# A change to a kernel

A Trainium2 kernel in Tile for eight cores. Each change is traced through the code before it is run; then its result is given, and at the end why.

## The inputs

From the reference program:

~~~python
kernel_name = 'mk_sandwich_d1_jaxref_r8_9905da'
_drawn_inputs = setup_float32
def setup_float32(seed: int=0):
    np.random.seed(seed)
    _w = jnp.asarray
    def _L0_attn_setup():
        import jax, jax.numpy as jnp
        import numpy as np
        B, N, D = (8, 256, 128)
        key = jax.random.key(0)
        k1, k2, k3, k4 = jax.random.split(key, 4)
        data = jax.random.normal(k1, (B, N, D), dtype=jnp.float32)
        W1 = jax.random.normal(k2, (1, D), dtype=jnp.float32) * 0.02
        b1 = jnp.zeros((D,), dtype=jnp.float32)
        W2 = jax.random.normal(k3, (2 * D, D), dtype=jnp.float32) * 0.02
        return {'data': data, 'W1': W1, 'b1': b1, 'W2': W2}
    _L0_attn_in = _L0_attn_setup()
    def _L0_ffn_setup():
        import jax, jax.numpy as jnp
        import numpy as np
        D_IN, D_HID = (128, 512)
        def _ternary(key, shape):
            return jax.random.randint(key, shape, -1, 2).astype(jnp.float32)
        def _tlin(x, w, s):
            return jnp.einsum('bsi,oi->bso', x, w) * s
        key = jax.random.key(0)
        ks = jax.random.split(key, 12)
        inv = lambda fan: 1.0 / np.sqrt(fan).astype(np.float32)
        return {'x': jax.random.normal(ks[0], (4, 256, D_IN), dtype=jnp.float32), 'w1_w': _ternary(ks[1], (D_HID, D_IN)), 'w1_s': jax.random.uniform(ks[2], (D_HID,), dtype=jnp.float32) * inv(D_IN), 'w2_w': _ternary(ks[3], (D_HID, D_IN)), 'w2_s': jax.random.uniform(ks[4], (D_HID,), dtype=jnp.float32) * inv(D_IN), 'h1_w': _ternary(ks[5], (D_HID, D_HID)), 'h1_s': jax.random.uniform(ks[6], (D_HID,), dtype=jnp.float32) * inv(D_HID), 'h2_w': _ternary(ks[7], (D_HID, D_HID)), 'h2_s': jax.random.uniform(ks[8], (D_HID,), dtype=jnp.float32) * inv(D_HID), 'w3_w': _ternary(ks[9], (D_IN, D_HID)), 'w3_s': jax.random.uniform(ks[10], (D_IN,), dtype=jnp.float32) * inv(D_HID)}
    _L0_ffn_in = _L0_ffn_setup()
    _d = {'L0_attn_data': _L0_attn_in['data'], 'L0_attn_W1': _L0_attn_in['W1'], 'L0_attn_b1': _L0_attn_in['b1'], 'L0_attn_W2': _L0_attn_in['W2'], 'L0_ffn_w1_w': _L0_ffn_in['w1_w'], 'L0_ffn_w1_s': _L0_ffn_in['w1_s'], 'L0_ffn_w2_w': _L0_ffn_in['w2_w'], 'L0_ffn_w2_s': _L0_ffn_in['w2_s'], 'L0_ffn_h1_w': _L0_ffn_in['h1_w'], 'L0_ffn_h1_s': _L0_ffn_in['h1_s'], 'L0_ffn_h2_w': _L0_ffn_in['h2_w'], 'L0_ffn_h2_s': _L0_ffn_in['h2_s'], 'L0_ffn_w3_w': _L0_ffn_in['w3_w'], 'L0_ffn_w3_s': _L0_ffn_in['w3_s']}
    _x0 = _d['L0_attn_data']
    _d['L0_attn_data'] = jax.random.normal(jax.random.fold_in(jax.random.key(0), 1), (2, 1024, 128), dtype=_x0.dtype)
    del _x0
    return _d
def setup_float32(seed=0):
    import zlib
    import numpy as np
    out = dict(_drawn_inputs(seed))
    spreads = {'L0_attn_b1': (0.0, 0.269)}
    factors = {}
    for name, (base, spread) in spreads.items():
        noise = np.random.default_rng([zlib.crc32(name.encode()), seed]).standard_normal(out[name].shape)
        drawn = base * np.exp(spread * noise) if base else spread * noise
        out[name] = jnp.asarray(drawn.astype(out[name].dtype))
    for name, factor in factors.items():
        out[name] = (out[name] * factor).astype(out[name].dtype)
    return out
def setup_inputs():
    return {k: jnp.asarray(v).astype(jnp.bfloat16) for k, v in setup_float32(0).items()}
~~~

## The kernel

This version passes the check below.

~~~python
import concourse.bass as bass
from concourse import mybir
BF = mybir.dt.bfloat16
F32 = mybir.dt.float32
ACT = mybir.ActivationFunctionType
OP = mybir.AluOpType
ET = mybir.EngineType
def input_shard_spec():
    return {"L0_attn_data": ("core_a", None, None)}
def kernel(tc, ins, outs):
    nc = tc.nc
    out = outs[0]
    data = ins["L0_attn_data"]
    with (
        tc.sbuf_pool(name="sb", bufs=1) as sb,
        tc.psum_pool(name="pt", bufs=2) as pt,
        tc.psum_pool(name="pm", bufs=6) as pm,
    ):
        def T(shape, dt, name):
            return sb.tile(shape, dt, name=name)
        xa = T([128, 4, 2, 128], BF, "xa")
        xsrc = data[0].rearrange("(q p u) d -> p q u d", q=4, u=2)
        nc.sync.dma_start(out=xa[:], in_=xsrc)
        sraw = T([128, 4, 4], BF, "sraw")
        for i, n in enumerate(("w1", "w2", "h1", "h2")):
            nc.scalar.dma_start(out=sraw[:, i, :], in_=ins["L0_ffn_%s_s" % n].rearrange("(p j) -> p j", j=4))
        nat = {}
        for n in ("w1", "w2", "h1", "h2"):
            nat[n] = T([128, 4, 128 if n[0] == "w" else 512], BF, "nat_" + n)
        def wload(n):
            nc.sync.dma_start(out=nat[n][:], in_=ins["L0_ffn_%s_w" % n].rearrange("(p j) i -> p j i", j=4))
        wload("w1")
        wload("w2")
        w1rep = T([128, 128], BF, "w1rep")
        nc.sync.dma_start(out=w1rep[:], in_=ins["L0_attn_W1"][0:1, :].broadcast_to([128, 128]))
        b1b = T([128, 1], BF, "b1b")
        nc.sync.dma_start(out=b1b[:], in_=ins["L0_attn_b1"].rearrange("(p o) -> p o", o=1))
        s3 = T([128, 1], BF, "s3")
        nc.sync.dma_start(out=s3[:], in_=ins["L0_ffn_w3_s"].rearrange("(p o) -> p o", o=1))
        W2 = T([128, 2, 128], BF, "W2")
        nc.sync.dma_start(out=W2[:], in_=ins["L0_attn_W2"].rearrange("(h d) e -> d h e", h=2))
        wload("h1")
        wload("h2")
        w3n = T([128, 512], BF, "w3n")
        nc.sync.dma_start(out=w3n[:], in_=ins["L0_ffn_w3_w"][:, :])
        nc.scalar.preload_act_table_set("natural_log_exp_and_others")
        warm = T([128, 128], BF, "warm")
        nc.vector.memset(warm[:], 0.0)
        ident = T([128, 128], BF, "ident")
        nc.gpsimd.memset(ident[:], 1.0)
        nc.gpsimd.affine_select(
            out=ident[:], in_=ident[:], pattern=[[-1, 128]], compare_op=OP.is_equal,
            fill=0.0, base=0, channel_multiplier=1,
        )
        cen = T([128, 128], BF, "cen")
        nc.gpsimd.tensor_scalar(cen[:], ident[:], 1.0 / 128, None, OP.subtract)
        eps = T([128, 1], F32, "eps")
        nc.vector.memset(eps[:], 1e-5)
        nhalf = T([128, 1], F32, "nhalf")
        nc.vector.memset(nhalf[:], -0.5)
        pid = nc.vector.partition_id()
        g = pid % 4
        pw = pm.tile([128, 512], F32, name="pm")
        for i in range(24):
            nc.tensor.matmul(pw[:, :128], warm[:], warm[:], start=True, stop=True)
        xo = T([128, 2, 128], BF, "xo")
        nc.vector.tensor_copy(xo[:], xa[:, bass.ds(g, 1), :, :].rearrange("p q u d -> p (q u) d"))
        po = pt.tile([128, 2, 128], BF, name="pt")
        for t in range(2):
            nc.tensor.transpose(po[:, t, :], xo[:, t, :], ident[:])
        xoT = T([128, 256], BF, "xoT")
        nc.scalar.copy(xoT[:], po[:].rearrange("p t d -> p (t d)"))
        pc = pm.tile([128, 256], F32, name="pm")
        nc.tensor.matmul(pc[:], cen[:], xoT[:], start=True, stop=True)
        xcT = T([128, 256], BF, "xcT")
        nc.scalar.copy(xcT[:], pc[:])
        xT = T([128, 8, 128], BF, "xT")
        px = pt.tile([128, 8, 128], BF, name="pt")
        for m in range(8):
            nc.tensor.transpose(px[:, m, :], xa[:, m // 2, m % 2, :], ident[:])
        nc.scalar.copy(xT[:, 0:4, :], px[:, 0:4, :])
        nc.scalar.copy(xT[:, 4:8, :], px[:, 4:8, :])
        st = T([128, 8, 6], F32, "st")
        for m in range(8):
            nc.vector.bn_stats(out=st[:, m, :], in_=xa[:, m // 2, m % 2, :])
        dm = T([128, 8], F32, "dm")
        M2 = T([128, 8], F32, "M2")
        M2s = T([128, 8], F32, "M2s")
        nc.vector.tensor_tensor(dm[:], st[:, :, 1], st[:, :, 4], OP.subtract)
        nc.vector.tensor_tensor(M2s[:], st[:, :, 2], st[:, :, 5], OP.add)
        nc.vector.tensor_tensor(dm[:], dm[:], dm[:], OP.mult)
        nc.vector.scalar_tensor_tensor(M2[:], dm[:], 32.0, M2s[:], OP.mult, OP.add)
        kw = T([128, 10], F32, "kw")
        wv = T([128, 8], F32, "wv")
        nc.vector.tensor_scalar(wv[:], M2[:], 1.0 / 128, 1e-5, OP.mult, OP.add)
        nc.vector.scalar_tensor_tensor(kw[:, 0:8], wv[:], 1e-12, M2[:], OP.mult, OP.max)
        own8 = lambda a: a.rearrange("p (q u) -> p q u", u=2)[:, bass.ds(g, 1), :].rearrange("p q u -> p (q u)")
        nc.vector.tensor_copy(kw[:, 8:10], own8(wv[:]))
        kl = T([128, 10], F32, "kl")
        kr = T([128, 10], F32, "kr")
        nc.scalar.activation(kl[:], kw[:], ACT.Ln)
        nc.scalar.activation(kr[:], kl[:], ACT.Exp, scale=-0.5)
        kb = T([128, 8], BF, "kb")
        nc.vector.tensor_copy(kb[:], kr[:, 0:8])
        kown = T([128, 2], F32, "kown")
        nc.vector.tensor_copy(kown[:], own8(kr[:, 0:8]))
        mo = T([128, 2], F32, "mo")
        sto = st[:].rearrange("p (q u) s -> p q u s", u=2)[:, bass.ds(g, 1), :, :].rearrange("p q u s -> p (q u) s")
        nc.vector.tensor_tensor(mo[:], sto[:, :, 1], sto[:, :, 4], OP.add)
        nc.vector.tensor_scalar(mo[:], mo[:], 0.5, None, OP.mult)
        R = T([128, 4, 512], BF, "R")
        for c in range(4):
            p = pm.tile([128, 2, 256], F32, name="pm")
            for u in range(2):
                nc.tensor.matmul(p[:, u, :], xT[:, 2 * c + u, :], xcT[:], start=True, stop=True)
            src = p[:].rearrange("p u n -> p (u n)")
            if c % 2 == 0:
                nc.scalar.activation(R[:, c, :], src, ACT.Relu)
            else:
                nc.vector.tensor_scalar(R[:, c, :], src, 0.0, None, OP.max)
        dk = T([128, 2, 128], BF, "dk")
        for t in range(2):
            nc.vector.tensor_scalar(dk[:, t, :], ident[:], kown[:, t : t + 1], None, OP.mult)
        pk = pm.tile([128, 256], F32, name="pm")
        nc.tensor.matmul(pk[:], w1rep[:], dk[:].rearrange("p t n -> p (t n)"), start=True, stop=True)
        wk = T([128, 256], F32, "wk")
        nc.scalar.copy(wk[:], pk[:])
        pcnt = pm.tile([128, 256], F32, name="pm")
        for m in range(8):
            nc.tensor.matmul(
                pcnt[:], kb[:, m : m + 1].to_broadcast([128, 128]), R[:, m // 2, (m % 2) * 256 : (m % 2) * 256 + 256],
                start=m == 0, stop=m == 7,
            )
        b1 = T([128, 1], F32, "b1")
        nc.gpsimd.tensor_copy(b1[:], b1b[:])
        zk = T([128, 256], F32, "zk")
        nc.vector.tensor_tensor(zk[:], pcnt[:], wk[:], OP.mult)
        sp = T([128, 256], BF, "sp")
        nc.scalar.activation(sp[:], zk[:], ACT.Softplus, bias=b1[:])
        nc.scalar.preload_act_table_set("natural_log_exp_and_others")
        ln = T([128, 2, 128], BF, "ln")
        for t in range(2):
            nc.vector.tensor_scalar(ln[:, t, :], xo[:, t, :], mo[:, t : t + 1], kr[:, 8 + t : 9 + t], OP.subtract, OP.mult)
        pl = pt.tile([128, 2, 128], BF, name="pt")
        for t in range(2):
            nc.tensor.transpose(pl[:, t, :], ln[:, t, :], ident[:])
        lnT = T([128, 2, 128], BF, "lnT")
        nc.vector.tensor_copy(lnT[:], pl[:])
        py = []
        for t in range(2):
            p = pm.tile([128, 128], F32, name="pm")
            nc.tensor.matmul(p[:], lnT[:, t, :], W2[:, 0, :], start=True, stop=False)
            py.append(p)
        for t in range(2):
            nc.tensor.matmul(py[t][:], sp[:, t * 128 : t * 128 + 128], W2[:, 1, :], start=False, stop=True)
        diag = T([128, 4, 4, 128], BF, "diag")
        for i in range(4):
            nc.gpsimd.tensor_tensor(
                diag[:, i, :, :], ident[:, None, :].to_broadcast([128, 4, 128]),
                sraw[:, i, :, None].to_broadcast([128, 4, 128]), OP.mult,
            )
        s3f = T([128, 1], F32, "s3f")
        nc.gpsimd.tensor_copy(s3f[:], s3[:])
        diag3 = T([128, 128], BF, "diag3")
        nc.gpsimd.tensor_scalar(diag3[:], ident[:], s3f[:], None, OP.mult)
        flip = [0]
        def evac(dst, src):
            flip[0] += 1
            if flip[0] % 2:
                nc.scalar.copy(dst, src)
            else:
                nc.vector.tensor_copy(dst, src)
        wT = {}
        for i, n in ((0, "w1"), (1, "w2")):
            wT[n] = T([128, 4, 128], BF, "T_" + n)
            p = pt.tile([128, 4, 128], F32, name="pt")
            for j in range(4):
                nc.tensor.matmul(p[:, j, :], nat[n][:, j, :], diag[:, i, j, :], start=True, stop=True)
            evac(wT[n][:], p[:])
        for i, n in ((2, "h1"), (3, "h2")):
            wT[n] = T([128, 4, 4, 128], BF, "T_" + n)
            for ji in range(4):
                p = pt.tile([128, 4, 128], F32, name="pt")
                for jo in range(4):
                    src = nat[n][:, jo, :].rearrange("p (i j) -> p j i", j=4)[:, ji, :]
                    nc.tensor.matmul(p[:, jo, :], src, diag[:, i, jo, :], start=True, stop=True)
                evac(wT[n][:, ji, :, :], p[:])
        w3T = T([128, 4, 128], BF, "w3T")
        p = pt.tile([128, 4, 128], F32, name="pt")
        for ji in range(4):
            nc.tensor.matmul(p[:, ji, :], w3n[:].rearrange("p (i j) -> p j i", j=4)[:, ji, :], diag3[:], start=True, stop=True)
        evac(w3T[:], p[:])
        def stats(src, name):
            s6 = T([128, 6], F32, "s6" + name)
            mv = T([128, 2], F32, "mv" + name)
            nc.vector.bn_stats(out=s6[:], in_=src)
            nc.vector.bn_aggr(out=mv[:], in_=s6[:])
            return mv
        def rsq(mv, name):
            l = T([128, 1], F32, "l" + name)
            r = T([128, 1], F32, "r" + name)
            nc.scalar.activation(l[:], mv[:, 1:2], ACT.Ln, bias=eps[:])
            nc.scalar.activation(r[:], l[:], ACT.Exp, scale=-0.5)
            return r
        H = range(2)
        mvy = [stats(py[t][:], "y%d" % t) for t in H]
        ry = [rsq(mvy[t], "y%d" % t) for t in H]
        x1 = [T([128, 128], F32, "x1%d" % t) for t in H]
        mv2, r2 = [], []
        for t in H:
            nc.vector.scalar_tensor_tensor(x1[t][:], py[t][:], ry[t][:], xo[:, t, :], OP.mult, OP.add)
            mv2.append(stats(x1[t][:], "2%d" % t))
        r2 = [rsq(mv2[t], "2%d" % t) for t in H]
        l2T = []
        for t in H:
            ln2 = T([128, 128], BF, "ln2%d" % t)
            nc.vector.tensor_scalar(ln2[:], x1[t][:], mv2[t][:, 0:1], r2[t][:], OP.subtract, OP.mult)
            p = pt.tile([128, 128], BF, name="pt")
            nc.tensor.transpose(p[:], ln2[:], ident[:])
            lt = T([128, 128], BF, "l2T%d" % t)
            nc.vector.tensor_copy(lt[:], p[:])
            l2T.append(lt)
        x1s = []
        for t in H:
            sh = T([128, 1], F32, "sh%d" % t)
            nc.gpsimd.tensor_tensor(sh[:], mvy[t][:, 0:1], ry[t][:], OP.mult)
            xs = T([128, 128], F32, "x1s%d" % t)
            nc.gpsimd.tensor_scalar(xs[:], x1[t][:], sh[:], None, OP.subtract)
            x1s.append(xs)
        hs = []
        zz = []
        for t in H:
            z1 = pm.tile([128, 4, 128], F32, name="pm")
            z2 = pm.tile([128, 4, 128], F32, name="pm")
            for j in range(4):
                nc.tensor.matmul(z1[:, j, :], wT["w1"][:, j, :], l2T[t][:], start=True, stop=True)
            for j in range(4):
                nc.tensor.matmul(z2[:, j, :], wT["w2"][:, j, :], l2T[t][:], start=True, stop=True)
            zz.append((z1, z2))
        for t in H:
            z1, z2 = zz[t]
            h = T([128, 4, 128], BF, "h%d" % t)
            for v in range(2):
                sl = T([128, 2, 128], F32, "sl%d%d" % (t, v))
                nc.scalar.activation(sl[:], z1[:, 2 * v : 2 * v + 2, :], ACT.Silu)
                nc.vector.tensor_tensor(h[:, 2 * v : 2 * v + 2, :], sl[:], z2[:, 2 * v : 2 * v + 2, :], OP.mult)
            hs.append(h)
        for n in ("h1", "h2"):
            nh = []
            for t in H:
                p = pm.tile([128, 4, 128], F32, name="pm")
                for jo in range(4):
                    for ji in range(4):
                        nc.tensor.matmul(p[:, jo, :], wT[n][:, ji, jo, :], hs[t][:, ji, :], start=ji == 0, stop=ji == 3)
                h = T([128, 4, 128], BF, n + "o%d" % t)
                for v in range(2):
                    nc.scalar.activation(h[:, 2 * v : 2 * v + 2, :], p[:, 2 * v : 2 * v + 2, :], ACT.Gelu)
                nh.append(h)
            hs = nh
        every = T([128, 2, 8, 128], BF, "every")
        with tc.collective(replica_groups=[list(range(8))], shared_outs=[every[:]], sems=2) as cc:
            for t in H:
                pf = pm.tile([128, 128], F32, name="pm")
                for ji in range(4):
                    nc.tensor.matmul(pf[:], hs[t][:, ji, :], w3T[:, ji, :], start=ji == 0, stop=ji == 3)
                mvf = stats(pf[:], "f%d" % t)
                wf = T([128, 1], F32, "wf%d" % t)
                rf = T([128, 1], F32, "rf%d" % t)
                nc.vector.tensor_scalar(wf[:], mvf[:, 1:2], 1e-5, None, OP.add)
                nc.gpsimd.tensor_tensor(rf[:], wf[:], nhalf[:], OP.pow)
                u = T([128, 128], F32, "u%d" % t)
                mine = T([128, 128], BF, "mine%d" % t)
                nc.vector.tensor_scalar(u[:], pf[:], mvf[:, 0:1], rf[:], OP.subtract, OP.mult)
                nc.vector.tensor_tensor(mine[:], u[:], x1s[t][:], OP.add)
                cc.remote_dma_broadcast_einops(every[:, t, :, :], mine[:], remote_sem=cc.sems[t], repeat="R p f -> S p R f")
            dst = out[:, :, :].rearrange("b (q p u) d -> p u (b q) d", q=4, u=2)
            for t in H:
                cc.wait_inc(cc.sems[t], 16, acquire=[every[:, t, :, :]])
                nc.sync.dma_start(out=dst[:, t, :, :], in_=every[:, t, :, :])
~~~

## The check

Each version is built for the chip and then run in the instruction-level simulator with its race detector on. The run must end, and the outputs must be finite and agree with the reference within bounds. A version can fail by a data race, a semaphore race, a deadlock, NaN or inf, wrong values, a read of memory that it has not written, or a refusal by the build. The simulator fills memory that was never written with NaN and refuses most reads of bytes that still belong to an earlier tile. Tile gives a tile its slot at its first write; tiles of one tag take their slots in the order in which the code first writes them, while other ready work may be reordered; a deadlock over slots is found when the kernel is built.

## Change 1, to the kernel above

~~~diff
--- before.py
+++ after.py
@@ -5,8 +5,18 @@
 ACT = mybir.ActivationFunctionType
 OP = mybir.AluOpType
 ET = mybir.EngineType
+LNEXP = "natural_log_exp_and_others"
 def input_shard_spec():
-    return {"L0_attn_data": ("core_a", None, None)}
+    ax = ("core_a", "core_b", "hbm")
+    spec = {"L0_attn_data": ("core_a", None, None)}
+    for n in ("w1", "w2", "h1", "h2", "w3"):
+        if n[0] == "h":
+            spec["L0_ffn_%s_w" % n] = (("core_a", "core_b"), "hbm")
+            spec["L0_ffn_%s_s" % n] = (("core_a", "core_b"),)
+        else:
+            spec["L0_ffn_%s_w" % n] = (ax, None)
+            spec["L0_ffn_%s_s" % n] = (ax,)
+    return spec
 def kernel(tc, ins, outs):
     nc = tc.nc
     out = outs[0]
@@ -15,181 +25,186 @@
         tc.sbuf_pool(name="sb", bufs=1) as sb,
         tc.psum_pool(name="pt", bufs=2) as pt,
         tc.psum_pool(name="pm", bufs=6) as pm,
+        tc.manual_schedule(engines={ET.PE, ET.Activation, ET.DVE, ET.Pool, ET.SP}),
     ):
         def T(shape, dt, name):
             return sb.tile(shape, dt, name=name)
+        every = T([128, 2, 8, 128], BF, "every")
+        wall0 = T([128, 2, 8, 64], BF, "wall0")
+        wall1 = T([128, 8, 256], BF, "wall1")
+        wall2 = T([128, 8, 320], BF, "wall2")
+        nc.scalar.preload_act_table_set(LNEXP)
         xa = T([128, 4, 2, 128], BF, "xa")
-        xsrc = data[0].rearrange("(q p u) d -> p q u d", q=4, u=2)
-        nc.sync.dma_start(out=xa[:], in_=xsrc)
-        sraw = T([128, 4, 4], BF, "sraw")
+        nc.sync.dma_start(out=xa[:], in_=data[0].rearrange("(q p u) d -> p q u d", q=4, u=2))
+        sraw = T([64, 2], BF, "sraw")
+        srah = T([128, 2], BF, "srah")
         for i, n in enumerate(("w1", "w2", "h1", "h2")):
-            nc.scalar.dma_start(out=sraw[:, i, :], in_=ins["L0_ffn_%s_s" % n].rearrange("(p j) -> p j", j=4))
+            sd = sraw if i < 2 else srah
+            nc.scalar.dma_start(out=sd[:, i % 2 : i % 2 + 1], in_=ins["L0_ffn_%s_s" % n].rearrange("(p j) -> p j", j=1))
         nat = {}
-        for n in ("w1", "w2", "h1", "h2"):
-            nat[n] = T([128, 4, 128 if n[0] == "w" else 512], BF, "nat_" + n)
-        def wload(n):
-            nc.sync.dma_start(out=nat[n][:], in_=ins["L0_ffn_%s_w" % n].rearrange("(p j) i -> p j i", j=4))
-        wload("w1")
-        wload("w2")
-        w1rep = T([128, 128], BF, "w1rep")
-        nc.sync.dma_start(out=w1rep[:], in_=ins["L0_attn_W1"][0:1, :].broadcast_to([128, 128]))
-        b1b = T([128, 1], BF, "b1b")
-        nc.sync.dma_start(out=b1b[:], in_=ins["L0_attn_b1"].rearrange("(p o) -> p o", o=1))
-        s3 = T([128, 1], BF, "s3")
-        nc.sync.dma_start(out=s3[:], in_=ins["L0_ffn_w3_s"].rearrange("(p o) -> p o", o=1))
-        W2 = T([128, 2, 128], BF, "W2")
-        nc.sync.dma_start(out=W2[:], in_=ins["L0_attn_W2"].rearrange("(h d) e -> d h e", h=2))
-        wload("h1")
-        wload("h2")
-        w3n = T([128, 512], BF, "w3n")
-        nc.sync.dma_start(out=w3n[:], in_=ins["L0_ffn_w3_w"][:, :])
-        nc.scalar.preload_act_table_set("natural_log_exp_and_others")
-        warm = T([128, 128], BF, "warm")
-        nc.vector.memset(warm[:], 0.0)
+        for n, p, i in (("w1", 64, 128), ("w2", 64, 128), ("h1", 128, 256), ("h2", 128, 256), ("w3", 16, 512)):
+            nat[n] = T([p, i], BF, "nat_" + n)
+        for n in ("h1", "h2", "w1"):
+            nc.sync.dma_start(out=nat[n][:], in_=ins["L0_ffn_%s_w" % n][:, :])
         ident = T([128, 128], BF, "ident")
         nc.gpsimd.memset(ident[:], 1.0)
         nc.gpsimd.affine_select(
             out=ident[:], in_=ident[:], pattern=[[-1, 128]], compare_op=OP.is_equal,
             fill=0.0, base=0, channel_multiplier=1,
         )
-        cen = T([128, 128], BF, "cen")
-        nc.gpsimd.tensor_scalar(cen[:], ident[:], 1.0 / 128, None, OP.subtract)
+        s3 = T([16, 1], BF, "s3")
+        w1rep = T([128, 128], BF, "w1rep")
+        W2 = T([128, 2, 128], BF, "W2")
+        b1b = T([128, 1], BF, "b1b")
+        nc.gpsimd.dma_start(out=nat["w2"][:], in_=ins["L0_ffn_w2_w"][:, :])
+        nc.gpsimd.dma_start(out=nat["w3"][:], in_=ins["L0_ffn_w3_w"][:, :])
+        nc.gpsimd.dma_start(out=s3[:], in_=ins["L0_ffn_w3_s"].rearrange("(p o) -> p o", o=1))
+        nc.gpsimd.dma_start(out=w1rep[:], in_=ins["L0_attn_W1"][0:1, :].broadcast_to([128, 128]))
+        nc.gpsimd.dma_start(out=W2[:], in_=ins["L0_attn_W2"].rearrange("(h d) e -> d h e", h=2))
+        nc.gpsimd.dma_start(out=b1b[:], in_=ins["L0_attn_b1"].rearrange("(p o) -> p o", o=1))
+        warm = T([128, 128], BF, "warm")
+        nc.vector.memset(warm[:], 0.0)
         eps = T([128, 1], F32, "eps")
         nc.vector.memset(eps[:], 1e-5)
         nhalf = T([128, 1], F32, "nhalf")
         nc.vector.memset(nhalf[:], -0.5)
         pid = nc.vector.partition_id()
         g = pid % 4
+        cen = T([128, 128], BF, "cen")
+        nc.vector.tensor_scalar(cen[:], ident[:], 1.0 / 128, None, OP.subtract)
+        diag = T([64, 2, 64], BF, "diag")
+        nc.vector.tensor_tensor(
+            diag[:], ident[0:64, None, 0:64].to_broadcast([64, 2, 64]),
+            sraw[:, :, None].to_broadcast([64, 2, 64]), OP.mult,
+        )
+        diagh = T([128, 2, 128], BF, "diagh")
+        nc.vector.tensor_tensor(
+            diagh[:], ident[:, None, :].to_broadcast([128, 2, 128]),
+            srah[:, :, None].to_broadcast([128, 2, 128]), OP.mult,
+        )
+        diag3 = T([16, 16], BF, "diag3")
+        nc.gpsimd.tensor_tensor(diag3[:], ident[0:16, 0:16], s3[:].to_broadcast([16, 16]), OP.mult)
+        b1 = T([128, 1], F32, "b1")
+        nc.gpsimd.tensor_copy(b1[:], b1b[:])
         pw = pm.tile([128, 512], F32, name="pm")
-        for i in range(24):
-            nc.tensor.matmul(pw[:, :128], warm[:], warm[:], start=True, stop=True)
+        def dummy(n):
+            for _ in range(n):
+                nc.tensor.matmul(pw[:, :128], warm[:], warm[:], start=True, stop=True)
+        dummy(24)
+        pw1 = pt.tile([128, 384], F32, name="pt")
+        pw2 = pt.tile([128, 320], F32, name="pt")
+        def wmm():
+            for i, n in ((0, "w1"), (1, "w2")):
+                nc.tensor.matmul(pw1[:, i * 64 : i * 64 + 64], nat[n][:], diag[:, i, :], start=True, stop=True)
+            for b in range(2):
+                nc.tensor.matmul(pw1[:, 128 + b * 128 : 256 + b * 128], nat["h1"][:, b * 128 : b * 128 + 128], diagh[:, 0, :], start=True, stop=True)
+        def wmm2():
+            for b in range(2):
+                nc.tensor.matmul(pw2[:, b * 128 : b * 128 + 128], nat["h2"][:, b * 128 : b * 128 + 128], diagh[:, 1, :], start=True, stop=True)
+            for ji in range(4):
+                nc.tensor.matmul(pw2[:, 256 + ji * 16 : 272 + ji * 16], nat["w3"][:, ji * 128 : ji * 128 + 128], diag3[:], start=True, stop=True)
         xo = T([128, 2, 128], BF, "xo")
         nc.vector.tensor_copy(xo[:], xa[:, bass.ds(g, 1), :, :].rearrange("p q u d -> p (q u) d"))
-        po = pt.tile([128, 2, 128], BF, name="pt")
+        po = pm.tile([128, 2, 128], BF, name="pm")
+        px = pm.tile([128, 8, 128], BF, name="pm")
         for t in range(2):
             nc.tensor.transpose(po[:, t, :], xo[:, t, :], ident[:])
+        for m in range(8):
+            nc.tensor.transpose(px[:, m, :], xa[:, m // 2, m % 2, :], ident[:])
         xoT = T([128, 256], BF, "xoT")
         nc.scalar.copy(xoT[:], po[:].rearrange("p t d -> p (t d)"))
         pc = pm.tile([128, 256], F32, name="pm")
         nc.tensor.matmul(pc[:], cen[:], xoT[:], start=True, stop=True)
+        wmm()
+        st = T([128, 8, 6], F32, "st")
+        def bn(m):
+            nc.vector.bn_stats(out=st[:, m, :], in_=xa[:, m // 2, m % 2, :])
+        for m in range(3):
+            bn(m)
         xcT = T([128, 256], BF, "xcT")
-        nc.scalar.copy(xcT[:], pc[:])
+        nc.vector.tensor_copy(xcT[:], pc[:])
         xT = T([128, 8, 128], BF, "xT")
-        px = pt.tile([128, 8, 128], BF, name="pt")
-        for m in range(8):
-            nc.tensor.transpose(px[:, m, :], xa[:, m // 2, m % 2, :], ident[:])
         nc.scalar.copy(xT[:, 0:4, :], px[:, 0:4, :])
         nc.scalar.copy(xT[:, 4:8, :], px[:, 4:8, :])
-        st = T([128, 8, 6], F32, "st")
-        for m in range(8):
-            nc.vector.bn_stats(out=st[:, m, :], in_=xa[:, m // 2, m % 2, :])
+        wl1 = T([128, 384], BF, "wl1")
+        nc.scalar.copy(wl1[:], pw1[:])
+        for m in range(3, 8):
+            bn(m)
+        R = T([128, 4, 512], BF, "R")
+        ps = []
+        for c in range(4):
+            p = pm.tile([128, 2, 256], F32, name="pm")
+            for u in range(2):
+                nc.tensor.matmul(p[:, u, :], xT[:, 2 * c + u, :], xcT[:], start=True, stop=True)
+            ps.append(p[:].rearrange("p u n -> p (u n)"))
+        wmm2()
+        dummy(8)
+        for c in range(3):
+            nc.scalar.activation(R[:, c, :], ps[c], ACT.Relu)
         dm = T([128, 8], F32, "dm")
         M2 = T([128, 8], F32, "M2")
         M2s = T([128, 8], F32, "M2s")
+        mo = T([128, 2], F32, "mo")
+        kw = T([128, 10], F32, "kw")
+        wv = T([128, 8], F32, "wv")
+        own8 = lambda a: a.rearrange("p (q u) -> p q u", u=2)[:, bass.ds(g, 1), :].rearrange("p q u -> p (q u)")
+        sto = st[:].rearrange("p (q u) s -> p q u s", u=2)[:, bass.ds(g, 1), :, :].rearrange("p q u s -> p (q u) s")
         nc.vector.tensor_tensor(dm[:], st[:, :, 1], st[:, :, 4], OP.subtract)
         nc.vector.tensor_tensor(M2s[:], st[:, :, 2], st[:, :, 5], OP.add)
         nc.vector.tensor_tensor(dm[:], dm[:], dm[:], OP.mult)
+        nc.vector.tensor_tensor(mo[:], sto[:, :, 1], sto[:, :, 4], OP.add)
         nc.vector.scalar_tensor_tensor(M2[:], dm[:], 32.0, M2s[:], OP.mult, OP.add)
-        kw = T([128, 10], F32, "kw")
-        wv = T([128, 8], F32, "wv")
+        nc.vector.tensor_scalar(mo[:], mo[:], 0.5, None, OP.mult)
         nc.vector.tensor_scalar(wv[:], M2[:], 1.0 / 128, 1e-5, OP.mult, OP.add)
         nc.vector.scalar_tensor_tensor(kw[:, 0:8], wv[:], 1e-12, M2[:], OP.mult, OP.max)
-        own8 = lambda a: a.rearrange("p (q u) -> p q u", u=2)[:, bass.ds(g, 1), :].rearrange("p q u -> p (q u)")
         nc.vector.tensor_copy(kw[:, 8:10], own8(wv[:]))
+        nc.vector.tensor_scalar(R[:, 3, :], ps[3], 0.0, None, OP.max)
         kl = T([128, 10], F32, "kl")
         kr = T([128, 10], F32, "kr")
         nc.scalar.activation(kl[:], kw[:], ACT.Ln)
         nc.scalar.activation(kr[:], kl[:], ACT.Exp, scale=-0.5)
+        nc.scalar.preload_act_table(ACT.Softplus)
         kb = T([128, 8], BF, "kb")
         nc.vector.tensor_copy(kb[:], kr[:, 0:8])
         kown = T([128, 2], F32, "kown")
         nc.vector.tensor_copy(kown[:], own8(kr[:, 0:8]))
-        mo = T([128, 2], F32, "mo")
-        sto = st[:].rearrange("p (q u) s -> p q u s", u=2)[:, bass.ds(g, 1), :, :].rearrange("p q u s -> p (q u) s")
-        nc.vector.tensor_tensor(mo[:], sto[:, :, 1], sto[:, :, 4], OP.add)
-        nc.vector.tensor_scalar(mo[:], mo[:], 0.5, None, OP.mult)
-        R = T([128, 4, 512], BF, "R")
-        for c in range(4):
-            p = pm.tile([128, 2, 256], F32, name="pm")
-            for u in range(2):
-                nc.tensor.matmul(p[:, u, :], xT[:, 2 * c + u, :], xcT[:], start=True, stop=True)
-            src = p[:].rearrange("p u n -> p (u n)")
-            if c % 2 == 0:
-                nc.scalar.activation(R[:, c, :], src, ACT.Relu)
-            else:
-                nc.vector.tensor_scalar(R[:, c, :], src, 0.0, None, OP.max)
-        dk = T([128, 2, 128], BF, "dk")
-        for t in range(2):
-            nc.vector.tensor_scalar(dk[:, t, :], ident[:], kown[:, t : t + 1], None, OP.mult)
-        pk = pm.tile([128, 256], F32, name="pm")
-        nc.tensor.matmul(pk[:], w1rep[:], dk[:].rearrange("p t n -> p (t n)"), start=True, stop=True)
-        wk = T([128, 256], F32, "wk")
-        nc.scalar.copy(wk[:], pk[:])
         pcnt = pm.tile([128, 256], F32, name="pm")
         for m in range(8):
             nc.tensor.matmul(
                 pcnt[:], kb[:, m : m + 1].to_broadcast([128, 128]), R[:, m // 2, (m % 2) * 256 : (m % 2) * 256 + 256],
                 start=m == 0, stop=m == 7,
             )
-        b1 = T([128, 1], F32, "b1")
-        nc.gpsimd.tensor_copy(b1[:], b1b[:])
+        dk = T([128, 2, 128], BF, "dk")
+        for t in range(2):
+            nc.vector.tensor_scalar(dk[:, t, :], ident[:], kown[:, t : t + 1], None, OP.mult)
+        pk = pm.tile([128, 256], F32, name="pm")
+        nc.tensor.matmul(pk[:], w1rep[:], dk[:].rearrange("p t n -> p (t n)"), start=True, stop=True)
+        wk = T([128, 256], F32, "wk")
+        nc.vector.tensor_copy(wk[:], pk[:])
         zk = T([128, 256], F32, "zk")
         nc.vector.tensor_tensor(zk[:], pcnt[:], wk[:], OP.mult)
         sp = T([128, 256], BF, "sp")
         nc.scalar.activation(sp[:], zk[:], ACT.Softplus, bias=b1[:])
-        nc.scalar.preload_act_table_set("natural_log_exp_and_others")
+        nc.scalar.preload_act_table_set(LNEXP)
         ln = T([128, 2, 128], BF, "ln")
         for t in range(2):
             nc.vector.tensor_scalar(ln[:, t, :], xo[:, t, :], mo[:, t : t + 1], kr[:, 8 + t : 9 + t], OP.subtract, OP.mult)
-        pl = pt.tile([128, 2, 128], BF, name="pt")
+        pl = pm.tile([128, 2, 128], BF, name="pm")
         for t in range(2):
             nc.tensor.transpose(pl[:, t, :], ln[:, t, :], ident[:])
         lnT = T([128, 2, 128], BF, "lnT")
         nc.vector.tensor_copy(lnT[:], pl[:])
+        wl2 = T([128, 320], BF, "wl2")
+        nc.vector.tensor_copy(wl2[:], pw2[:])
         py = []
         for t in range(2):
             p = pm.tile([128, 128], F32, name="pm")
             nc.tensor.matmul(p[:], lnT[:, t, :], W2[:, 0, :], start=True, stop=False)
             py.append(p)
+        dummy(8)
         for t in range(2):
             nc.tensor.matmul(py[t][:], sp[:, t * 128 : t * 128 + 128], W2[:, 1, :], start=False, stop=True)
-        diag = T([128, 4, 4, 128], BF, "diag")
-        for i in range(4):
-            nc.gpsimd.tensor_tensor(
-                diag[:, i, :, :], ident[:, None, :].to_broadcast([128, 4, 128]),
-                sraw[:, i, :, None].to_broadcast([128, 4, 128]), OP.mult,
-            )
-        s3f = T([128, 1], F32, "s3f")
-        nc.gpsimd.tensor_copy(s3f[:], s3[:])
-        diag3 = T([128, 128], BF, "diag3")
-        nc.gpsimd.tensor_scalar(diag3[:], ident[:], s3f[:], None, OP.mult)
-        flip = [0]
-        def evac(dst, src):
-            flip[0] += 1
-            if flip[0] % 2:
-                nc.scalar.copy(dst, src)
-            else:
-                nc.vector.tensor_copy(dst, src)
-        wT = {}
-        for i, n in ((0, "w1"), (1, "w2")):
-            wT[n] = T([128, 4, 128], BF, "T_" + n)
-            p = pt.tile([128, 4, 128], F32, name="pt")
-            for j in range(4):
-                nc.tensor.matmul(p[:, j, :], nat[n][:, j, :], diag[:, i, j, :], start=True, stop=True)
-            evac(wT[n][:], p[:])
-        for i, n in ((2, "h1"), (3, "h2")):
-            wT[n] = T([128, 4, 4, 128], BF, "T_" + n)
-            for ji in range(4):
-                p = pt.tile([128, 4, 128], F32, name="pt")
-                for jo in range(4):
-                    src = nat[n][:, jo, :].rearrange("p (i j) -> p j i", j=4)[:, ji, :]
-                    nc.tensor.matmul(p[:, jo, :], src, diag[:, i, jo, :], start=True, stop=True)
-                evac(wT[n][:, ji, :, :], p[:])
-        w3T = T([128, 4, 128], BF, "w3T")
-        p = pt.tile([128, 4, 128], F32, name="pt")
-        for ji in range(4):
-            nc.tensor.matmul(p[:, ji, :], w3n[:].rearrange("p (i j) -> p j i", j=4)[:, ji, :], diag3[:], start=True, stop=True)
-        evac(w3T[:], p[:])
+        dummy(8)
         def stats(src, name):
             s6 = T([128, 6], F32, "s6" + name)
             mv = T([128, 2], F32, "mv" + name)
@@ -203,66 +218,83 @@
             nc.scalar.activation(r[:], l[:], ACT.Exp, scale=-0.5)
             return r
         H = range(2)
-        mvy = [stats(py[t][:], "y%d" % t) for t in H]
-        ry = [rsq(mvy[t], "y%d" % t) for t in H]
-        x1 = [T([128, 128], F32, "x1%d" % t) for t in H]
-        mv2, r2 = [], []
-        for t in H:
-            nc.vector.scalar_tensor_tensor(x1[t][:], py[t][:], ry[t][:], xo[:, t, :], OP.mult, OP.add)
-            mv2.append(stats(x1[t][:], "2%d" % t))
-        r2 = [rsq(mv2[t], "2%d" % t) for t in H]
-        l2T = []
-        for t in H:
-            ln2 = T([128, 128], BF, "ln2%d" % t)
-            nc.vector.tensor_scalar(ln2[:], x1[t][:], mv2[t][:, 0:1], r2[t][:], OP.subtract, OP.mult)
-            p = pt.tile([128, 128], BF, name="pt")
-            nc.tensor.transpose(p[:], ln2[:], ident[:])
-            lt = T([128, 128], BF, "l2T%d" % t)
-            nc.vector.tensor_copy(lt[:], p[:])
-            l2T.append(lt)
-        x1s = []
-        for t in H:
-            sh = T([128, 1], F32, "sh%d" % t)
-            nc.gpsimd.tensor_tensor(sh[:], mvy[t][:, 0:1], ry[t][:], OP.mult)
-            xs = T([128, 128], F32, "x1s%d" % t)
-            nc.gpsimd.tensor_scalar(xs[:], x1[t][:], sh[:], None, OP.subtract)
-            x1s.append(xs)
-        hs = []
-        zz = []
-        for t in H:
-            z1 = pm.tile([128, 4, 128], F32, name="pm")
-            z2 = pm.tile([128, 4, 128], F32, name="pm")
-            for j in range(4):
-                nc.tensor.matmul(z1[:, j, :], wT["w1"][:, j, :], l2T[t][:], start=True, stop=True)
-            for j in range(4):
-                nc.tensor.matmul(z2[:, j, :], wT["w2"][:, j, :], l2T[t][:], start=True, stop=True)
-            zz.append((z1, z2))
-        for t in H:
-            z1, z2 = zz[t]
-            h = T([128, 4, 128], BF, "h%d" % t)
-            for v in range(2):
-                sl = T([128, 2, 128], F32, "sl%d%d" % (t, v))
-                nc.scalar.activation(sl[:], z1[:, 2 * v : 2 * v + 2, :], ACT.Silu)
-                nc.vector.tensor_tensor(h[:, 2 * v : 2 * v + 2, :], sl[:], z2[:, 2 * v : 2 * v + 2, :], OP.mult)
-            hs.append(h)
-        for n in ("h1", "h2"):
-            nh = []
-            for t in H:
-                p = pm.tile([128, 4, 128], F32, name="pm")
-                for jo in range(4):
-                    for ji in range(4):
-                        nc.tensor.matmul(p[:, jo, :], wT[n][:, ji, jo, :], hs[t][:, ji, :], start=ji == 0, stop=ji == 3)
-                h = T([128, 4, 128], BF, n + "o%d" % t)
+        with tc.collective(replica_groups=[list(range(8))], shared_outs=[every[:], wall0[:], wall1[:], wall2[:]], sems=5) as cc:
+            cc.remote_dma_broadcast_einops(
+                wall0[:], wl1[:, 0:128].rearrange("p (c o) -> p c o", c=2), remote_sem=cc.sems[4], repeat="R p c o -> S p c R o"
+            )
+            cc.remote_dma_broadcast_einops(wall1[:], wl1[:, 128:384], remote_sem=cc.sems[2], repeat="R p f -> S p R f")
+            cc.remote_dma_broadcast_einops(wall2[:], wl2[:], remote_sem=cc.sems[3], repeat="R p f -> S p R f")
+            cc.wait_inc(cc.sems[4], 16, acquire=[wall0[:]])
+            cc.wait_inc(cc.sems[2], 16, acquire=[wall1[:]])
+            cc.wait_inc(cc.sems[3], 16, acquire=[wall2[:]])
+            mvy = [stats(py[t][:], "y%d" % t) for t in H]
+            ry = [rsq(mvy[t], "y%d" % t) for t in H]
+            x1 = [T([128, 128], F32, "x1%d" % t) for t in H]
+            mv2 = []
+            for t in H:
+                nc.vector.scalar_tensor_tensor(x1[t][:], py[t][:], ry[t][:], xo[:, t, :], OP.mult, OP.add)
+                mv2.append(stats(x1[t][:], "2%d" % t))
+            r2 = [rsq(mv2[t], "2%d" % t) for t in H]
+            nc.scalar.preload_act_table(ACT.Silu)
+            l2T, ln2, p2 = [], [], []
+            for t in H:
+                l = T([128, 128], BF, "ln2%d" % t)
+                nc.vector.tensor_scalar(l[:], x1[t][:], mv2[t][:, 0:1], r2[t][:], OP.subtract, OP.mult)
+                ln2.append(l)
+                p = pm.tile([128, 128], BF, name="pm")
+                nc.tensor.transpose(p[:], l[:], ident[:])
+                p2.append(p)
+            for t in H:
+                lt = T([128, 128], BF, "l2T%d" % t)
+                nc.vector.tensor_copy(lt[:], p2[t][:])
+                l2T.append(lt)
+            x1s = []
+            for t in H:
+                sh = T([128, 1], F32, "sh%d" % t)
+                nc.gpsimd.tensor_tensor(sh[:], mvy[t][:, 0:1], ry[t][:], OP.mult)
+                xs = T([128, 128], F32, "x1s%d" % t)
+                nc.gpsimd.tensor_scalar(xs[:], x1[t][:], sh[:], None, OP.subtract)
+                x1s.append(xs)
+            def hblk(w, ji, jo):
+                return w[:, 2 * jo + ji // 2, (ji % 2) * 128 : (ji % 2) * 128 + 128]
+            hs, zz = [], []
+            for t in H:
+                z1 = pm.tile([128, 4, 128], F32, name="pm")
+                z2 = pm.tile([128, 4, 128], F32, name="pm")
+                for j in range(4):
+                    nc.tensor.matmul(z1[:, j, :], wall0[:, 0, 2 * j : 2 * j + 2, :].rearrange("p r o -> p (r o)"), l2T[t][:], start=True, stop=True)
+                for j in range(4):
+                    nc.tensor.matmul(z2[:, j, :], wall0[:, 1, 2 * j : 2 * j + 2, :].rearrange("p r o -> p (r o)"), l2T[t][:], start=True, stop=True)
+                zz.append((z1, z2))
+            for t in H:
+                z1, z2 = zz[t]
+                h = T([128, 4, 128], BF, "h%d" % t)
                 for v in range(2):
-                    nc.scalar.activation(h[:, 2 * v : 2 * v + 2, :], p[:, 2 * v : 2 * v + 2, :], ACT.Gelu)
-                nh.append(h)
-            hs = nh
-        every = T([128, 2, 8, 128], BF, "every")
-        with tc.collective(replica_groups=[list(range(8))], shared_outs=[every[:]], sems=2) as cc:
+                    sl = T([128, 2, 128], F32, "sl%d%d" % (t, v))
+                    nc.scalar.activation(sl[:], z1[:, 2 * v : 2 * v + 2, :], ACT.Silu)
+                    nc.vector.tensor_tensor(h[:, 2 * v : 2 * v + 2, :], sl[:], z2[:, 2 * v : 2 * v + 2, :], OP.mult)
+                hs.append(h)
+            nc.scalar.preload_act_table(ACT.Gelu)
+            for n, w in (("h1", wall1), ("h2", wall2)):
+                nh = []
+                for t in H:
+                    p = pm.tile([128, 4, 128], F32, name="pm")
+                    for jo in range(4):
+                        for ji in range(4):
+                            nc.tensor.matmul(p[:, jo, :], hblk(w, ji, jo), hs[t][:, ji, :], start=ji == 0, stop=ji == 3)
+                    h = T([128, 4, 128], BF, n + "o%d" % t)
+                    for v in range(2):
+                        nc.scalar.activation(h[:, 2 * v : 2 * v + 2, :], p[:, 2 * v : 2 * v + 2, :], ACT.Gelu)
+                    nh.append(h)
+                hs = nh
+            dst = out[:, :, :].rearrange("b (q p u) d -> p u (b q) d", q=4, u=2)
             for t in H:
                 pf = pm.tile([128, 128], F32, name="pm")
                 for ji in range(4):
-                    nc.tensor.matmul(pf[:], hs[t][:, ji, :], w3T[:, ji, :], start=ji == 0, stop=ji == 3)
+                    nc.tensor.matmul(
+                        pf[:].rearrange("p (r o) -> p r o", r=8), hs[t][:, ji, :], wall2[:, :, 256 + 16 * ji : 272 + 16 * ji],
+                        start=ji == 0, stop=ji == 3,
+                    )
                 mvf = stats(pf[:], "f%d" % t)
                 wf = T([128, 1], F32, "wf%d" % t)
                 rf = T([128, 1], F32, "rf%d" % t)
@@ -273,7 +305,6 @@
                 nc.vector.tensor_scalar(u[:], pf[:], mvf[:, 0:1], rf[:], OP.subtract, OP.mult)
                 nc.vector.tensor_tensor(mine[:], u[:], x1s[t][:], OP.add)
                 cc.remote_dma_broadcast_einops(every[:, t, :, :], mine[:], remote_sem=cc.sems[t], repeat="R p f -> S p R f")
-            dst = out[:, :, :].rearrange("b (q p u) d -> p u (b q) d", q=4, u=2)
             for t in H:
                 cc.wait_inc(cc.sems[t], 16, acquire=[every[:, t, :, :]])
                 nc.sync.dma_start(out=dst[:, t, :, :], in_=every[:, t, :, :])
~~~

### Trace

1. Hunks in order.
 - Spec: w1, w2, w3 rows split over eight cores; h1, h2 rows four ways and columns two ways; scales split like rows.
 - Header: `tc.manual_schedule` over five engines.
 - Tiles: `every`, `wall0`, `wall1`, `wall2` declared at the top; `nat`, `sraw`, `srah`, `s3` shrink.
 - Loads spread over the sync, scalar and gpsimd queues; `diag`, `diagh`, `diag3` resized.
 - PSUM: `pw1`, `pw2` are the only `pt` tiles; `po`, `px`, `pl`, `p2` move to `pm`; `pw` stays in use through later `dummy(8)` calls.
 - Order of bn_stats, R, counts and copies changed; `wl1`, `wl2` added.
 - Collective widened to five semaphores; three weight broadcasts added; weights read from the walls.

2. Shard sizes. w1: 512/8 = 64 rows, matching `T([64,128])`. h1: 512/4 = 128 rows and 512/2 = 256 columns, matching `(128, 256)`. w3: 128/8 = 16 rows, matching `(16, 512)`. Scales are 64, 128 and 16 long, matching `sraw`, `srah`, `s3` with j=1. With `g = pid % 4` and `dst` ordered `(b q)`, the rank reads as core_a*4 + core_b*2 + hbm. The mesh order is not printed, but the retained `g` and `dst` lines fix core_a as the high part; the order of the low two axes follows the tuple in `ax`.

3. Do the transformed weights land where they are read? w1: `nat["w1"]` [64,128] as stationary and `diag[:,0,:]` [64,64] as moving give [128 inputs, 64 outputs] = w transposed times s, in `pw1` columns 0:64; w2 takes 64:128. `wl1[:,0:128]` viewed as (c, o) puts w1 at c=0. With `S p c R o`, `wall0[:,0,2j:2j+2,:]` is outputs 128j to 128j+127: j=0 takes ranks 0,1; j=3 takes 6,7. Feature order is plain, so h[p, j, :] is feature 128j+p.

4. h1: rank R holds output block R//2 and input half R%2. `pw1[:,128+b*128:...]` holds input sub-block b. `hblk(ji,jo)` picks rank 2*jo+ji//2, columns (ji%2)*128. Trip (0,0): rank 0, column 0. Trip ji=1, jo=2: rank 4, column 128, which is input block 1. Trip (3,3): rank 7, column 128, input block 3. All agree. h2 is the same at `wl2[:,0:256]`.

5. w3: `pw2[:,256+16ji:...]` is [128,16], inputs of block ji, the rank's 16 outputs. The moving operand `wall2[:, :, 256+16ji:272+16ji]` is [128,8,16] and the output view is (r o), 128 columns in rank order. The last slice ends at 320 = the tile's width. The stationary `hs` has inputs on the partitions. The product is right.

6. PSUM banks. `pw1` is 384*4 = 1536 bytes, `pw2` 1280, `px` 8*128*2 = 2048, each `ps` tile 2048: one bank each, 2+6 = 8 in all. Do the several `start=True` products in one bank harm each other? The Trainium skill's PSUM page says `first_mm` clears bits over the bank and not data; every product in `pw1`, `pw2` and `ps` is complete in one instruction. The accumulating groups in `p` for h1/h2 run each jo to `ji == 3` before the next jo begins. `py[0]` and `py[1]` stay open across `dummy(8)`, but these are separate banks from `pw`.

7. Can the long-lived `pw` deadlock the pool? Tiles: pw, po, px, pc, ps0, ps1 fill six. ps2 is the seventh while `pw` is still needed by later dummies. A strict rotation would make it wait for `pw`, which is released only later in PE order. Slots, however, come from a free pool: `po` was released by `nc.scalar.copy(xoT...)`, `px` by both `xT` copies, `pc` by the `xcT` copy, all written before ps2. At the widest here five tiles are needed at once: pw and four ps.

8. Continuing: pcnt, pk and pl can use `pc`, `px` or the ps banks freed by the three scalar Relus and DVE's R3. R3 precedes `kb` on DVE, so pcnt's operands all exist. py0, py1 have freed slots too. Inside the collective p2 takes two after pw is done; zz needs four, giving six with p2, and `l2T` copies free p2 before h1's products. No slot cycle appears.

9. In-order engine cycles. DVE waits for `ident` (Pool, near its head) and `sraw` (scalar queue, after only the table preload). DVE's xo, then PE transposes, then scalar xoT, then PE pc, then DVE xcT after three bn_stats. PE's `wmm` needs diag and diagh, written earlier on DVE. Scalar's wl1 waits on wmm, which needs nothing from later scalar work. `wmm2` needs diag3, whose Pool line waits only for s3's DMA and for `ident`, written earlier on Pool. Scalar Ln waits for kw; DVE's R3 comes after kw and waits on ps3 only. `kb` waits for kr. DVE wk waits for pk, whose dk comes earlier on DVE; DVE's lnT waits on pl, which follows pk on PE. Finally wl2 waits on pw2, done long before. No edge runs backwards.

10. Cross-core order: each core sends wall0, wall1, wall2 before its first `wait_inc`, and the sources depend on local inputs alone. Thus no core's sends of the walls wait for a peer's wall data. Semaphores 4, 2, 3 and 0, 1 are each used by one broadcast, so one stream cannot meet another's wait. The count 16 equals the one used for `every` with the same eight-rank group; whether the four-axis pattern on wall0 alters it is inside the helper and not shown. Walls are written only remotely and read after `acquire=[...]`.

11. Activation tables and legality. Softplus is preloaded after Exp and used before LNEXP returns; Silu follows both `rsq` pairs; Gelu follows all Silu calls. Copies and Relu sit in every set per the Trainium skill's ScalarE page. Pool's compute touches only SBUF: ident, diag3, b1, sh, x1s, rf. DVE's new reads of pc, pk, pw2 take one PSUM input each. Two-input DVE operands start at partition 0. SBUF use is small: the walls add 2048+4096+5120 bytes per partition while the nat tiles shrink by more.

12. Weighing: index maps, slots, orders and semaphores all close. The riskiest new access is PE's read of the walls, closed by `cc.wait_inc(..., 16, acquire=[wall...])`; the long-held `pw` is the second, closed by the earlier releases of po, px and pc. The expected result is a pass, with residual doubt over unseen collective and manual-order behaviour.

Verdict before the run: it passes the check (chance of passing: 77 in 100).

### Result

The version passed the check.

## Why change 1 passed

A near version was refused by the build:

~~~text
AssertionError: matmul: the stationary operand (lhsT) lowers to [[3072, 128], [384, 2], [1, 64]], which must be a [K, M] pattern with exactly one free dimension (got 3 dims including the partition dim); slice or rearrange lhsT so its free dims merge (the compiler back end: "RHS AP can only have one free dimension")
~~~

From that version to this one (the hunks that bear on the fault; 2 others are left out):

~~~diff
--- before.py
+++ after.py
@@ -11,6 +11,10 @@
     spec = {"L0_attn_data": ("core_a", None, None)}
     for n in ("w1", "w2", "h1", "h2", "w3"):
-        spec["L0_ffn_%s_w" % n] = (ax, None)
-        spec["L0_ffn_%s_s" % n] = (ax,)
+        if n[0] == "h":
+            spec["L0_ffn_%s_w" % n] = (("core_a", "core_b"), "hbm")
+            spec["L0_ffn_%s_s" % n] = (("core_a", "core_b"),)
+        else:
+            spec["L0_ffn_%s_w" % n] = (ax, None)
+            spec["L0_ffn_%s_s" % n] = (ax,)
     return spec
 def kernel(tc, ins, outs):
@@ -27,14 +31,17 @@
             return sb.tile(shape, dt, name=name)
         every = T([128, 2, 8, 128], BF, "every")
-        wall1 = T([128, 8, 384], BF, "wall1")
+        wall0 = T([128, 2, 8, 64], BF, "wall0")
+        wall1 = T([128, 8, 256], BF, "wall1")
         wall2 = T([128, 8, 320], BF, "wall2")
         nc.scalar.preload_act_table_set(LNEXP)
         xa = T([128, 4, 2, 128], BF, "xa")
         nc.sync.dma_start(out=xa[:], in_=data[0].rearrange("(q p u) d -> p q u d", q=4, u=2))
-        sraw = T([64, 4], BF, "sraw")
+        sraw = T([64, 2], BF, "sraw")
+        srah = T([128, 2], BF, "srah")
         for i, n in enumerate(("w1", "w2", "h1", "h2")):
-            nc.scalar.dma_start(out=sraw[:, i : i + 1], in_=ins["L0_ffn_%s_s" % n].rearrange("(p j) -> p j", j=1))
+            sd = sraw if i < 2 else srah
+            nc.scalar.dma_start(out=sd[:, i % 2 : i % 2 + 1], in_=ins["L0_ffn_%s_s" % n].rearrange("(p j) -> p j", j=1))
         nat = {}
-        for n, p, i in (("w1", 64, 128), ("w2", 64, 128), ("h1", 64, 512), ("h2", 64, 512), ("w3", 16, 512)):
+        for n, p, i in (("w1", 64, 128), ("w2", 64, 128), ("h1", 128, 256), ("h2", 128, 256), ("w3", 16, 512)):
             nat[n] = T([p, i], BF, "nat_" + n)
         for n in ("h1", "h2", "w1"):
@@ -80,14 +92,14 @@
                 nc.tensor.matmul(pw[:, :128], warm[:], warm[:], start=True, stop=True)
         dummy(24)
-        pw1 = pt.tile([128, 6, 64], F32, name="pt")
+        pw1 = pt.tile([128, 384], F32, name="pt")
         pw2 = pt.tile([128, 320], F32, name="pt")
         def wmm():
             for i, n in ((0, "w1"), (1, "w2")):
-                nc.tensor.matmul(pw1[:, i, :], nat[n][:], diag[:, i, :], start=True, stop=True)
-            for ji in range(4):
-                nc.tensor.matmul(pw1[:, 2 + ji, :], nat["h1"][:, ji * 128 : ji * 128 + 128], diag[:, 2, :], start=True, stop=True)
+                nc.tensor.matmul(pw1[:, i * 64 : i * 64 + 64], nat[n][:], diag[:, i, :], start=True, stop=True)
+            for b in range(2):
+                nc.tensor.matmul(pw1[:, 128 + b * 128 : 256 + b * 128], nat["h1"][:, b * 128 : b * 128 + 128], diagh[:, 0, :], start=True, stop=True)
         def wmm2():
-            for ji in range(4):
-                nc.tensor.matmul(pw2[:, ji * 64 : ji * 64 + 64], nat["h2"][:, ji * 128 : ji * 128 + 128], diag[:, 3, :], start=True, stop=True)
+            for b in range(2):
+                nc.tensor.matmul(pw2[:, b * 128 : b * 128 + 128], nat["h2"][:, b * 128 : b * 128 + 128], diagh[:, 1, :], start=True, stop=True)
             for ji in range(4):
                 nc.tensor.matmul(pw2[:, 256 + ji * 16 : 272 + ji * 16], nat["w3"][:, ji * 128 : ji * 128 + 128], diag3[:], start=True, stop=True)
@@ -207,7 +219,11 @@
             return r
         H = range(2)
-        with tc.collective(replica_groups=[list(range(8))], shared_outs=[every[:], wall1[:], wall2[:]], sems=4) as cc:
-            cc.remote_dma_broadcast_einops(wall1[:], wl1[:], remote_sem=cc.sems[2], repeat="R p f -> S p R f")
+        with tc.collective(replica_groups=[list(range(8))], shared_outs=[every[:], wall0[:], wall1[:], wall2[:]], sems=5) as cc:
+            cc.remote_dma_broadcast_einops(
+                wall0[:], wl1[:, 0:128].rearrange("p (c o) -> p c o", c=2), remote_sem=cc.sems[4], repeat="R p c o -> S p c R o"
+            )
+            cc.remote_dma_broadcast_einops(wall1[:], wl1[:, 128:384], remote_sem=cc.sems[2], repeat="R p f -> S p R f")
             cc.remote_dma_broadcast_einops(wall2[:], wl2[:], remote_sem=cc.sems[3], repeat="R p f -> S p R f")
+            cc.wait_inc(cc.sems[4], 16, acquire=[wall0[:]])
             cc.wait_inc(cc.sems[2], 16, acquire=[wall1[:]])
             cc.wait_inc(cc.sems[3], 16, acquire=[wall2[:]])
@@ -240,6 +256,6 @@
                 nc.gpsimd.tensor_scalar(xs[:], x1[t][:], sh[:], None, OP.subtract)
                 x1s.append(xs)
-            def wcols(w, off, j):
-                return w[:, 2 * j : 2 * j + 2, off : off + 64]
+            def hblk(w, ji, jo):
+                return w[:, 2 * jo + ji // 2, (ji % 2) * 128 : (ji % 2) * 128 + 128]
             hs, zz = [], []
             for t in H:
@@ -247,7 +263,7 @@
                 z2 = pm.tile([128, 4, 128], F32, name="pm")
                 for j in range(4):
-                    nc.tensor.matmul(z1[:, j, :], wcols(wall1, 0, j), l2T[t][:], start=True, stop=True)
+                    nc.tensor.matmul(z1[:, j, :], wall0[:, 0, 2 * j : 2 * j + 2, :].rearrange("p r o -> p (r o)"), l2T[t][:], start=True, stop=True)
                 for j in range(4):
-                    nc.tensor.matmul(z2[:, j, :], wcols(wall1, 64, j), l2T[t][:], start=True, stop=True)
+                    nc.tensor.matmul(z2[:, j, :], wall0[:, 1, 2 * j : 2 * j + 2, :].rearrange("p r o -> p (r o)"), l2T[t][:], start=True, stop=True)
                 zz.append((z1, z2))
             for t in H:
@@ -260,5 +276,5 @@
                 hs.append(h)
             nc.scalar.preload_act_table(ACT.Gelu)
-            for n, w, off in (("h1", wall1, 128), ("h2", wall2, 0)):
+            for n, w in (("h1", wall1), ("h2", wall2)):
                 nh = []
                 for t in H:
@@ -266,5 +282,5 @@
                     for jo in range(4):
                         for ji in range(4):
-                            nc.tensor.matmul(p[:, jo, :], wcols(w, off + 64 * ji, jo), hs[t][:, ji, :], start=ji == 0, stop=ji == 3)
+                            nc.tensor.matmul(p[:, jo, :], hblk(w, ji, jo), hs[t][:, ji, :], start=ji == 0, stop=ji == 3)
                     h = T([128, 4, 128], BF, n + "o%d" % t)
                     for v in range(2):
~~~

The place that could most easily have broken is the stationary operand read across ranks. The near version gathered all of w1, w2 and h1 into `wall1` [128, 8, 384]. Its `wcols(w, off, j)` took two ranks' 64 columns as lhsT.

The message shows that operand as [[3072, 128], [384, 2], [1, 64]]. The row is 8*384 = 3072 elements and the ranks lie 384 apart, so the two free dims cannot merge. The build demands exactly one free dimension. The deciding rule comes from the message.

Two layouts now satisfy it. For w1 and w2, `wall0` [128, 2, 8, 64] receives its data with `repeat="R p c o -> S p c R o"`, so ranks are 64 apart. Then `wall0[:, 0, 2 * j : 2 * j + 2, :].rearrange("p r o -> p (r o)")` is [[64, 2], [1, 64]], one run of 128 from 128j.

For h1 and h2 the shard becomes 128 outputs by 256 inputs. Each 128 by 128 block therefore lies inside one rank, and `hblk` returns 128 adjacent columns of rank 2*jo + ji//2. Those indices match the spec's four-way row and two-way column split, so the values stay right.

In `wall2[:, :, 256 + 16 * ji : 272 + 16 * ji]` the ranks stay 320 apart, but it is the moving operand, and this build accepted it.

On a chip. No chip run of this version is shown, and a pass in the simulator leaves that open.

The trace in hindsight. The forecast was right. Steps 3 and 4 decided it: they map rank, half and column for w1 and the h weights correctly, but they never test whether those slices have one free dimension as stationary operands, the point on which the near version was refused.

Step 11 is false: "the nat tiles shrink by more". With the old `w3n` counted among them, they go from 11264 to 2560 bytes per partition, 8704 less, while the walls add 11264. Step 1 is false in a detail: `srah` and `diagh` are new tiles, so the one does not shrink and the other is not resized.

Step 10 left open whether the four-axis pattern changes the count. A pushed broadcast adds 2 per sender, 16 from eight, and the run passed with 16. Step 2 took the axis order from the `ax` tuple; the passing values bear it out.

To carry over. When weights gathered from several ranks become a matmul's stationary operand, write out the slice's steps and check that its free dims merge into one: with the ranks outermost and several adjacent columns taken from each, the rank step must equal the width taken per rank, or the block must lie inside one rank.
